# A change to a kernel

A Trainium2 kernel in raw Bass. Each change is traced through the code before it is run; then its result is given, and at the end why.

## The inputs

From the reference program:

~~~python
kernel_name = 'mk_gnn_preln_d4_gnn_r32_6e287a'
~~~

The reference program's inputs, by name, type and shape:

~~~text
x: float32 [3125, 256]
src: int32 [50000]
dst: int32 [50000]
edge_attr_64: float32 [50000, 64]
L0_gnn_W1: float32 [256, 256]
L0_gnn_b1: float32 [256]
L0_gnn_W2: float32 [256, 256]
L0_gnn_att_src: float32 [256]
L0_gnn_att_dst: float32 [256]
L0_gnn_b2: float32 [256]
L1_gnn_W1: float32 [64, 256]
L1_gnn_b1: float32 [256]
L1_gnn_W2: float32 [256, 256]
L1_gnn_b2: float32 [256]
L1_gnn_U1: float32 [512, 256]
L1_gnn_c1: float32 [256]
L1_gnn_U2: float32 [256, 256]
L1_gnn_c2: float32 [256]
L2_gnn_W_msg: float32 [512, 256]
L2_gnn_b_msg: float32 [256]
L2_gnn_W_upd: float32 [512, 256]
L2_gnn_b_upd: float32 [256]
L2_gnn_gamma: float32 [256]
L2_gnn_beta: float32 [256]
L3_gnn_W: float32 [256, 256]
L3_gnn_att_src: float32 [8, 32]
L3_gnn_att_dst: float32 [8, 32]
L3_gnn_bias: float32 [256]
L3_gnn_ln_gamma: float32 [256]
L3_gnn_ln_beta: float32 [256]
~~~

## The kernel

This version passes the check below. Parts that the changes do not touch are left out, as marked.

~~~python
import concourse.bass as bass
from concourse import mybir
from concourse.alu_op_type import AluOpType as ALU
from contextlib import ExitStack, contextmanager
FP32 = mybir.dt.float32
BF16 = mybir.dt.bfloat16
I32 = mybir.dt.int32
ACT = mybir.ActivationFunctionType
X_AXIS = mybir.AxisListType.X
P = 128
N = 3125
E = 50000
D = 256
HEADS = 8
RBF = 64
REAL_TILES = -(-N // P)
NT = REAL_TILES + 1
PAIRS = NT // 2
GROUP = 8
ROUND = 2 * GROUP
STEPS = -(-(E // P + REAL_TILES) // ROUND) * ROUND
# ... lines 22 to 35 left out
TW = D + HEADS
GW = D + 2 * HEADS
# ... lines 38 to 41 left out
class Ordered:
    def __init__(self, engine, semaphore):
        self.engine, self.semaphore, self.base, self.n = engine, semaphore, 0, 0
    def done(self, instruction):
        instruction.then_inc(self.semaphore, 1)
        self.n += 1
        self.engine.wait_ge(self.semaphore, self.base + self.n)
    def start(self, instruction):
        instruction.then_inc(self.semaphore, 1)
        self.n += 1
    @contextmanager
    def loop(self, low, high, per):
        start = self.base + self.n
        with self.engine.Fori(low, high) as it:
            self.base, self.n = start + (it - low) * per, 0
            yield it
            assert self.n == per, (self.n, per)
        self.base, self.n = start + (high - low) * per, 0
def gnn_four_layers(nc, x, src, dst, edge_attr, g1_w, g1_b, g2_w, g2_as, g2_ad, g2_b,
# ... lines 61 to 64 left out
    with ctx:
        def sb(name, shape, dt=FP32):
            return ctx.enter_context(nc.sbuf_tensor(name, shape, dt))
        def sem(name):
            return ctx.enter_context(nc.semaphore(name))
# ... lines 70 to 77 left out
        table_gate = dram("table_gate", (NT * P, D))
        table_msg = dram("table_msg", (NT * P, D))
        table_heads = dram("table_heads", (NT * P, TW))
        X = sb("X", [P, NT, D])
        acc = sb("acc", [P, NT, GW])
        H = sb("H", [P, NT, TW])
        HT = sb("HT", [P, NT, 2, P])
        Q = sb("Q", [P, NT * D])
        G = sb("G", [P, ROUND, GW])
# ... lines 87 to 92 left out
        w_c = sb("w_c", [P, 2, D + 2])
# ... lines 94 to 100 left out
        b_add = sb("b_add", [P, D])
        gam_msg = sb("gam_msg", [P, D])
        gam_heads = sb("gam_heads", [P, D])
# ... lines 104 to 107 left out
        parts_gate = sb("parts_gate", [3, D], BF16)
        ones_bf = sb("ones_bf", [3, P], BF16)
# ... lines 110 to 125 left out
        stats = sb("stats", [P, NT, 6])
        mean2 = sb("mean2", [P, NT])
        gap = sb("gap", [P, NT])
        var = sb("var", [P, NT])
# ... lines 130 to 137 left out
        banks = [PS[:, i, :] for i in range(8)]
# ... lines 139 to 170 left out
        G_b = [G[:, 0:GROUP, :], G[:, GROUP:ROUND, :], G_more[:, 0:GROUP, :], G_more[:, GROUP:ROUND, :]]
# ... lines 172 to 178 left out
        hidden = [Q[:, 2048 + b * 1024:3072 + b * 1024].rearrange("p (h e) -> p h e", h=2) for b in range(2)]
# ... lines 180 to 183 left out
        pads_set = sem("pads_set")
        consts = sem("consts")
        x_in = sem("x_in")
        edges_in = sem("edges_in")
        weights_in = sem("weights_in")
        rbf_copied = sem("rbf_copied")
        codes = sem("codes")
        codes_T = sem("codes_T")
        hist_oh = sem("hist_oh")
        hist_mm = sem("hist_mm")
        hist_add = sem("hist_add")
        counts = sem("counts")
        totals = sem("totals")
        deg_ready = sem("deg_ready")
        dinv_ready = sem("dinv_ready")
        tiles_known = sem("tiles_known")
        steps_known = sem("steps_known")
        steps_out = sem("steps_out")
        steps_in = sem("steps_in")
        shift_ready = sem("shift_ready")
        shifted = sem("shifted")
        slots_copied = sem("slots_copied")
        slots_ready = sem("slots_ready")
        seg_ready = sem("seg_ready")
        seg_T = sem("seg_T")
        seg_rows_ready = sem("seg_rows_ready")
        seg_stored = sem("seg_stored")
        seg_back = sem("seg_back")
        reset_ready = sem("reset_ready")
        reset_stored = sem("reset_stored")
        first_T = sem("first_T")
        first_ready = sem("first_ready")
        pe_go = sem("pe_go")
        dve_seq = sem("dve_seq")
# ... lines 218 to 223 stand in the diff
                if after is not None:
                    self.made = after.made
                    self.totals = {k: totals.get(k, 0) + after.totals.get(k, 0) for k in totals | after.totals}
            def __call__(self, what):
                if what not in self.made:
                    self.made[what] = sem(f"{self.name}_{what}")
                return self.made[what]
            def at(self, what, count):
                return self(what), self.totals.get(what, 0) + count
        norm = {"var": 1, "std": 1, "rstd": 1}
        pair_wise = {"tr": 4 * PAIRS, "ht": PAIRS, "mm": 4 * PAIRS, "row": NT, "stored": 16 * PAIRS}
        n0 = Phase("n0")
        n1 = Phase("n1", n0, norm | {"h": NT, "tr": 4 * PAIRS, "mm": 4 * PAIRS, "out": NT, "stored": 16 * PAIRS})
# ... lines 237 to 243 stand in the diff
        g0 = Phase("g0")
        g1 = Phase("g1")
        four = {f"rows{b}": 16 * 4 * ROUNDS for b in range(4)}
        four |= {"idx_ready": 4 * ROUNDS, "onehot": STEPS, "mm": STEPS, "added": STEPS}
        g2 = Phase("g2", g0, four)
        g3 = Phase("g3", g2, four)
        eight = {f"rows{b}": 16 * GROUP * TURNS for b in range(LIVE)} | {f"reset{b}": 16 * ROUNDS for b in range(2)}
        eight |= {k: STEPS for k in ("onehot", "mm", "added", "oh_tr", "ad_mm", "as_tr")}
        eight |= {k: 2 * ROUNDS for k in ("idx_ready", "ad_copy", "small", "rho_in", "rho_ex", "rho", "rho_mm", "rescale")}
        eight |= {k: 4 * ROUNDS for k in ("oh_evac", "scan", "ex")}
        eight |= {"max_tr": (GROUP + 1) * 2 * ROUNDS}
        g4 = Phase("g4", g1, eight)
        REST = 16 * (2 + 1 + 1 + 7 + 1 + 2 + 1 + 3)
        gate = Phase("gate")
        prep = Phase("prep")
        def step_values(engine_type, row, start, count, top):
            return nc.values_load_multi_w_load_instructions(step_row[0:1, row, bass.ds(start, count)],
                                                            engines=[engine_type], min_val=0, max_val=top,
                                                            skip_runtime_bounds_check_because=
                                                            "the step table is worked out on the chip within its bounds")[1]
        def rounds(engine, body, count):
            body(0, True, False)
            with engine.Fori(1, count - 1) as it:
                body(it, False, False)
            body(count - 1, False, True)
# ... lines 269 to 280 stand in the diff
            seq.done(nc.vector.scalar_tensor_tensor(out=var[:, :], in0=var[:, :], scalar=1.0 / D, in1=gap[:, :],
                                                    op0=ALU.mult, op1=ALU.add))
            nc.vector.tensor_scalar(var[:, :], var[:, :], EPS, None, ALU.add).then_inc(ph("var"), 1)
            seq.engine.wait_ge(*ph.at("std", 1))
            seq.done(nc.vector.reciprocal(rstd[:, :], nmr[:, :]))
            nc.vector.scalar_tensor_tensor(out=nmr[:, :], in0=mean2[:, :], scalar=-0.5, in1=rstd[:, :],
                                           op0=ALU.mult, op1=ALU.mult).then_inc(ph("rstd"), 1)
        def norm_sqrt(act, ph):
            act.wait_ge(*ph.at("var", 1))
            nc.scalar.activation(nmr[:, :], var[:, :], ACT.Sqrt).then_inc(ph("std"), 1)
        def norm_relu_rows(act, ph):
            def pair(it, first_pair):
                for k in range(2):
                    if not first_pair:
                        act.wait_ge(*ph.at("tr", 4 * it - 2 + 2 * k))
                    t = 2 * it + k
                    nc.scalar.activation(rows[:, k:k + 1, :], X[:, bass.ds(t, 1), :], ACT.Relu,
                                         bias=nmr[:, bass.ds(t, 1)], scale=rstd[:, bass.ds(t, 1)]).then_inc(ph("h"), 1)
            act.wait_ge(*ph.at("rstd", 1))
            pair(0, True)
            with act.Fori(1, PAIRS) as it:
                pair(it, False)
        @block.sync
        def _(sp):
# ... lines 305 to 313 left out
            sp.dma_start(X[:, 0:N // P, :], x[0:full, :].rearrange("(t p) d -> p t d", p=P)).then_inc(x_in, 16)
            sp.dma_start(X[0:N - full, N // P, :], x[full:N, :]).then_inc(x_in, 16)
# ... lines 316 to 320 left out
            sp.dma_start(w_c[:, :, 0:D], blocks(g2_w)).then_inc(prep("w_in"), 16)
            sp.dma_start(w_heads[:, :, 0:D], blocks(a_w)).then_inc(prep("w_in"), 16)
            for i, v in enumerate((g2_as, g2_ad, a_as.rearrange("h c -> (h c)"), a_ad.rearrange("h c -> (h c)"))):
                sp.dma_start(att_vec[:, i, :], everywhere(v)).then_inc(prep("w_in"), 16)
# ... lines 325 to 345 left out
            def store_rows(ph, ready, table, rows_t, width):
                with sp.Fori(0, PAIRS) as it:
                    sp.wait_ge(*ph.at(ready, 2 * it + 2))
                    sp.dma_start(table[bass.ds(it * 2 * P, 2 * P), :].rearrange("(t p) d -> p t d", p=P),
                                 rows_t[:, bass.ds(2 * it, 2), 0:width]).then_inc(ph("stored"), 16)
            store_rows(n0, "out", table_gcn, acc, D)
            sp.wait_ge(*n0.at("mm", 4 * PAIRS))
            sp.dma_start(w_b[:, :, :], blocks(e_u2)).then_inc(rest, 16)
            sp.wait_ge(prep("gate_parts"), 1)
            for i in range(3):
                sp.dma_start(parts_gate[i:i + 1, :], part_gate[:, i, :]).then_inc(rest, 16)
# ... lines 357 to 359 left out
            sp.dma_start(slot_rows[1:STEPS * P + 1].rearrange("(q p e) -> p q e", p=ROWS, e=P), seg_rows).then_inc(seg_stored, 16)
            sp.dma_start(slot_rows[0:1].rearrange("(o e) -> o e", o=1), edge_pad[:, 0:1]).then_inc(seg_stored, 16)
            sp.wait_ge(seg_stored, 32)
            sp.dma_start(prev_rows, slot_rows[0:STEPS * P].rearrange("(q p e) -> p q e", p=ROWS, e=P)).then_inc(seg_back, 16)
            sp.wait_ge(reset_ready, 1)
            sp.dma_start(reset_rows[0:STEPS * P].rearrange("(q p e) -> p q e", p=ROWS, e=P), prev_rows).then_inc(reset_stored, 16)
            sp.dma_start(reset_rows[STEPS * P:STEPS * P + P].rearrange("(o e) -> o e", o=1), edge_pad[:, :]).then_inc(reset_stored, 16)
            sp.wait_ge(reset_stored, 32)
            def reset_loads(ph, heads):
                def one(it, b, reused):
                    if reused:
# ... lines 371 to 379 left out
            store_rows(n1, "row", table_gat, H, D + 1)
            reset_loads(g1, 1)
            sp.wait_ge(*n1.at("mm", 4 * PAIRS))
            sp.dma_start(w_c[:, :, 0:D], blocks(e_w2)).then_inc(gate("w_in"), 16)
            store_rows(n2, "xrow", table_gate, H, D)
            sp.wait_ge(rbf_copied, 48)
            def rbf_round(it, first_round):
                e0 = step_values(mybir.EngineType.SP, 1, ROUND * it, ROUND, E)
                for k in range(ROUND):
                    if not first_round:
                        sp.wait_ge(gate("rbf_T"), ROUND * (it - 1) + k + 1)
                    sp.dma_start(rbf_rows[:, k, :], rbf_pad[bass.ds(e0[k], P), :]).then_inc(gate(f"rbf{k // 4}"), 16)
# ... lines 392 to 403 stand in the diff
            full = N // P
            with sp.Fori(0, full // 2) as it:
                sp.wait_ge(*n5.at("xrow", 2 * it + 2))
                sp.dma_start(out[bass.ds(it * 2 * P, 2 * P), :].rearrange("(t p) d -> p t d", p=P),
                             X[:, bass.ds(2 * it, 2), :]).then_inc(out_stored, 16)
            sp.wait_ge(*n5.at("xrow", full + 1))
            sp.dma_start(out[full * P:N, :], X[0:N - full * P, full, :]).then_inc(out_stored, 16)
            sp.wait_ge(out_stored, 16 * (full // 2 + 1))
        @block.gpsimd
        def _(pool):
# ... lines 414 to 416 left out
            pool.memset(X[:, N // P:NT, :], 0.0).then_inc(pads_set, 1)
# ... lines 418 to 420 left out
            pool.memset(ones_bf[:, :], 1.0).then_inc(consts, 1)
            seq.done(pool.memset(ident[:, :], 0.0))
            pool.affine_select(out=ident[:, :], in_=ident[:, :], compare_op=ALU.not_equal, fill=1.0,
                               base=0, pattern=[[-1, P]], channel_multiplier=1).then_inc(consts, 1)
            pool.iota(iota_row[:, :], pattern=[[1, P]], base=0, channel_multiplier=0,
                      allow_small_or_imprecise_dtypes=True).then_inc(consts, 1)
            pool.iota(iota_bf[:, :], pattern=[[1, P]], base=0, channel_multiplier=0,
                      allow_small_or_imprecise_dtypes=True).then_inc(consts, 1)
# ... lines 429 to 436 stand in the diff
                            pool.wait_ge(*ph.at("mm", per * (turns * (it - 1) + b + 1)))
                        pool.tensor_copy(idx[:, b * per:(b + 1) * per],
                                         srcI[:, bass.ds(per * (turns * it + b), per)]).then_inc(ph("idx_ready"), 1)
                        pool.wait_ge(*ph.at("idx_ready", turns * it + b + 1))
                        pool.sem_inc(ph("go"), 1)
                        for k in range(per):
                            pool.indirect_dma_start(
# ... lines 444 to 449 stand in the diff
            fours = [G[:, 4 * q:4 * q + 4, :] for q in range(4)]
# ... lines 451 to 468 stand in the diff
            act.wait_ge(deg_ready, 1)
            nc.scalar.activation(dinv[:, :], tb[:, 2, :], ACT.Sqrt).then_inc(dinv_ready, 1)
            norm_sqrt(act, n0)
            norm_relu_rows(act, n0)
            def evac_transposed(ph, func, first_done=0):
                def pair(it, first_pair, last_pair):
                    if not first_pair:
                        act.wait_ge(*ph.at("mm", 4 * it))
                    act.wait_ge(*ph.at("tr", 4 * it + 4))
                    nc.scalar.activation(HTs.rearrange("p a b c -> p (a b c)"), banks[3], func).then_inc(ph("ht"), 1)
                return pair
            def attention_node_rows(ph, func, heads, rows_of):
                evac = evac_transposed(ph, func)
                def pair(it, first_pair, last_pair):
                    if rows_of is not None:
                        rows_of(it, first_pair)
                    evac(it, first_pair, last_pair)
                    for k in range(2):
                        act.wait_ge(*ph.at("mm", 4 * it + 2 * k + 2))
                        nc.scalar.activation(H[:, bass.ds(2 * it + k, 1), 0:D + heads],
                                             banks[4 + k][:, 0:D + heads].unsqueeze(1), ACT.Copy).then_inc(ph("row"), 1)
                rounds(act, pair, PAIRS)
            def attention_phase(ph, heads):
# ... lines 492 to 504 left out
                def scales(g, b, low, high):
                    for k in range(low, high):
                        nc.scalar.activation(G_b[b][:, k, 0:D], G_b[b][:, k, 0:D], ACT.Identity,
                                             scale=G_b[b][:, k, D:D + 1]).then_inc(ph("act_scaled"), 1)
# ... lines 509 to 530 left out
            def rows_pair(ph, consumed):
                def pair(it, first_pair, last_pair):
                    for k in range(2):
                        if not first_pair:
                            act.wait_ge(*ph.at("tr", 4 * it - 2 + 2 * k))
                            if consumed:
                                act.wait_ge(*ph.at("xrow", 2 * it - 1 + k))
                        t = 2 * it + k
                        nc.scalar.activation(rows[:, k:k + 1, :], X[:, bass.ds(t, 1), :], ACT.Relu,
                                             bias=nmr[:, bass.ds(t, 1)], scale=rstd[:, bass.ds(t, 1)]).then_inc(ph("h"), 1)
                return pair
            def keep_pair(ph):
                def pair(it):
                    act.wait_ge(*ph.at("tr", 4 * it + 4))
                    nc.scalar.activation(HT[:, bass.ds(2 * it, 2), :, :].rearrange("p a b c -> p a (b c)"),
                                         banks[3].rearrange("p (a c) -> p a c", a=2), ACT.Copy).then_inc(ph("ht"), 1)
# ... lines 547 to 649 left out
        def _(pe):
# ... lines 651 to 741 left out
            def attention_phase(ph, heads, scores):
# ... lines 743 to 809 left out
                rounds(pe, turn, TURNS)
            pe.wait_ge(prep("w_ready"), 2)
            node_products(n1, w_c, D + 2, "agg", ("row", "nd"))
            attention_phase(g1, 1, n1.at("nd", NT))
            def n2_pair(it, first_pair, last_pair):
                pe.wait_ge(*n2.at("h", 2 * it + 2))
                if not first_pair:
                    pe.wait_ge(*n2.at("ht", it))
                for k in range(2):
                    for c in range(2):
                        nc.tensor.transpose(banks[3][:, (2 * k + c) * P:(2 * k + c + 1) * P],
                                            rows[:, k, c * P:(c + 1) * P], ident[:, :]).then_inc(n2("tr"), 1)
            rounds(pe, n2_pair, PAIRS)
            pe.wait_ge(prep("rest_in"), REST)
            pe.wait_ge(gate("w_in"), 16)
            def rbf_T(it, q, j, reused):
                pe.wait_ge(gate(f"rbf{q}"), 64 * (it + 1))
                if reused:
                    pe.wait_ge(gate("cols"), j)
                pe.sem_inc(pe_go, 1)
                for k in range(4):
                    nc.tensor.transpose(banks[0][0:RBF, k * P:(k + 1) * P], rbf_rows[:, 4 * q + k, :],
                                        ident[:, :]).then_inc(gate("rbf_T"), 1)
            def hid_mm(j, q, reused):
                pe.wait_ge(gate("cols"), j + 1)
                for h in range(2):
                    if reused:
# ... lines 837 to 852 stand in the diff
            def gate_round(it, first_round, last_round):
                for q in range(4):
                    j = 4 * it + q
                    if not (last_round and q >= 2):
# ... lines 857 to 867 stand in the diff
            for k in range(4):
                scatter(ROUNDS - 1, 12 + k, g2, False)
            def n3_pair(it, first_pair, last_pair):
                pe.wait_ge(*n3.at("agg", it + 1))
                if not first_pair:
                    pe.wait_ge(*n3.at("ht", it))
                for k in range(2):
                    for c in range(2):
                        nc.tensor.transpose(banks[3][:, (2 * k + c) * P:(2 * k + c + 1) * P],
                                            rows[:, k, c * P:(c + 1) * P], ident[:, :]).then_inc(n3("tr"), 1)
                pe.wait_ge(*n3.at("ht", it + 1))
                for h in range(2):
                    if not first_pair:
                        pe.wait_ge(*n3.at("act", 2 * it - 1 + h))
                    for c in range(4):
                        moving = (HT[:, bass.ds(2 * it, 2), c, :] if c < 2 else HTs[:, :, c - 2, :])
                        nc.tensor.matmul(banks[1 + h][:, 0:2 * P], w_a[:, c, h * P:(h + 1) * P], moving,
                                         start=c == 0, stop=c == 3).then_inc(n3("hid"), 1)
                pe.wait_ge(*n3.at("act", 2 * it + 2))
                for k in range(2):
                    if not first_pair:
                        pe.wait_ge(*n3.at("out", 2 * it - 1 + k))
                    for h in range(2):
                        nc.tensor.matmul(banks[4 + k][:, 0:D], upd_T[:, h, k * P:(k + 1) * P], w_b[:, h, :],
                                         start=h == 0, stop=h == 1).then_inc(n3("mm"), 1)
            rounds(pe, n3_pair, PAIRS)
            node_products(n3b, w_msg, 2 * D, "h", ("row", "out"))
            def msg_T(j, q, reused):
                pe.wait_ge(*g3.at("onehot", 4 * j + 4))
                if reused:
                    pe.wait_ge(*g3.at("oh_evac", j))
                for k in range(4):
                    nc.tensor.transpose(banks[2][:, k * P:(k + 1) * P], onehot[:, (4 * q + k) % ROUND, :],
                                        ident[:, :]).then_inc(g3("oh_tr"), 1)
            def msg_q(j, q, tile_of, reused):
                pe.wait_ge(*g3.at("oh_evac", j + 1))
                for k in range(4):
                    if reused and k % 2 == 0:
                        pe.wait_ge(*g3.at("sum", 2 * j - 1 + k // 2))
                    nc.tensor.matmul(banks[k // 2][:, (k % 2) * D:(k % 2 + 1) * D], onehotT_msg[:, 4 * q + k, :],
                                     Q[:, bass.ds(tile_of[4 * q + k] * D, D)], start=True, stop=True).then_inc(g3("qmm"), 1)
            msg_T(0, 0, False)
            def msg_round(it, first_round, last_round):
                tile_of = step_values(mybir.EngineType.PE, 0, ROUND * it, ROUND, NT - 1)
                for q in range(4):
# ... lines 913 to 916 left out
                    if not (first_round and q == 0):
                        back = (q - 1) % 4
# ... lines 919 to 946 left out
        def _(dve):
# ... lines 948 to 1087 left out
            nc.vector.tensor_scalar(prev_rows, seg_rows, -BIG, None, ALU.mult).then_inc(reset_ready, 1)
            dve.wait_ge(first_T, QS)
            nc.vector.tensor_copy(first[:, :], banks[1][:, 0:STEPS]).then_inc(first_ready, 1)
# ... lines 1091 to 1093 left out
            def tiles_of(step0, count):
                return step_values(mybir.EngineType.DVE, 0, step0, count, NT - 1)
            def add_step(ph, step, k, reg, width, very_first):
                dve.wait_ge(*ph.at("mm", step + 1))
                if not very_first:
                    dve.wait_ge(*ph.at("added", step))
                nc.vector.tensor_tensor(acc[:, bass.ds(reg, 1), 0:width], acc[:, bass.ds(reg, 1), 0:width],
                                        banks[4 + k % 2][:, 0:width].unsqueeze(1), ALU.add).then_inc(ph("added"), 1)
            for k in range(ROUND):
                make_onehot(0, k, g0)
            def gcn_round(it, first_round, last_round):
                regs = tiles_of(ROUND * it, ROUND)
                for k in range(ROUND):
                    add_step(g0, ROUND * it + k, k, regs[k], D, first_round and k == 0)
                    if not last_round:
                        make_onehot(it + 1, k, g0)
            rounds(dve, gcn_round, ROUNDS)
            dve.wait_ge(*g0.at("added", STEPS))
            def score_columns(ph, heads, it, k):
                dve.wait_ge(*ph.at("row", 2 * it + k + 1))
                nc.vector.tensor_copy(nd[:, bass.ds(2 * it + k, 1), 0:2 * heads],
                                      banks[4 + k][:, D:D + 2 * heads].unsqueeze(1)).then_inc(ph("nd"), 1)
            dve.wait_ge(prep("rest_in"), REST)
            def n1_pair(it, first_pair, last_pair):
                for k in range(2):
                    if not first_pair:
                        dve.wait_ge(*n1.at("tr", 4 * it - 2 + 2 * k))
                    t = 2 * it + k
                    nc.vector.scalar_tensor_tensor(out=rows[:, k:k + 1, :], in0=acc[:, bass.ds(t, 1), 0:D],
                                                   scalar=dinv[:, bass.ds(t, 1)], in1=b_gcn[:, :].unsqueeze(1),
                                                   op0=ALU.mult, op1=ALU.add).then_inc(n1("agg"), 1)
                for k in range(2):
                    score_columns(n1, 1, it, k)
# ... lines 1127 to 1133 stand in the diff
                ade = att[:, 0:16 * GROUP].rearrange("p (k c) -> p k c", k=GROUP)
                asd, add_ = ade[:, :, 0:heads], ade[:, :, heads:w]
                top = att[:, 128:128 + n].rearrange("p (k h) -> p k h", k=GROUP)
                z = att[:, 192:192 + 3 * n].rearrange("p (a k h) -> p a k h", a=3, k=GROUP)
                zf = att[:, 192:192 + 3 * n]
                expo = att[:, 384:384 + 2 * n].rearrange("p (a k h) -> p a k h", a=2, k=GROUP)
                ex1 = att[:, 512:512 + n].rearrange("p (k h) -> p k h", k=GROUP)
# ... lines 1141 to 1145 left out
                def scans(turn_of, g, b, reused):
# ... lines 1147 to 1149 left out
                    if reused:
# ... lines 1151 to 1158 left out
                def adds(g, b, regs, first_group, last_groups):
# ... lines 1160 to 1212 left out
                def turn(it, first_turn, last_turn):
                    for b in range(LIVE):
# ... lines 1215 to 1220 left out
                        regs = tiles_of(GROUP * g, GROUP)
# ... lines 1222 to 1228 left out
                dve.wait_ge(*ph.at("added", STEPS))
            def attention_end(heads):
# ... lines 1231 to 1233 left out
                seq.done(nc.vector.tensor_tensor(ws, acc[:, :, D + heads:D + 2 * heads],
                                                 lonely[:, :].unsqueeze(2).broadcast_to([P, NT, heads]), ALU.add))
                seq.done(nc.vector.scalar_tensor_tensor(out=dn, in0=acc[:, :, D:D + heads], scalar=1e-16, in1=ws,
                                                        op0=ALU.add, op1=ALU.add))
                seq.done(nc.vector.reciprocal(dn, dn))
                seq.done(nc.vector.tensor_tensor(ws, ws, dn, ALU.mult))
                wide = [P, NT, heads, D // heads]
                seq.done(nc.vector.tensor_tensor(num, num, dn.unsqueeze(3).broadcast_to(wide), ALU.mult))
                seq.done(nc.vector.tensor_tensor(own, own, ws.unsqueeze(3).broadcast_to(wide), ALU.mult))
                seq.done(nc.vector.tensor_tensor(num, num, own, ALU.add))
            def on_tiles(row):
                return row[:, :].unsqueeze(1).broadcast_to([P, NT, D])
            attention_phase(g1, 1)
            attention_end(1)
            seq.done(nc.vector.tensor_tensor(acc[:, :, 0:D], acc[:, :, 0:D], on_tiles(b_gat), ALU.add))
            seq.done(nc.vector.scalar_tensor_tensor(out=X[:, :, :], in0=acc[:, :, 0:D], scalar=0.0, in1=X[:, :, :],
                                                    op0=ALU.max, op1=ALU.add))
            norm_stats(seq, X, n2)
            def n2_pair(it, first_pair, last_pair):
                for k in range(2):
                    t = 2 * it + k
                    dve.wait_ge(*n2.at("h", t + 1))
                    nc.vector.tensor_scalar(H[:, bass.ds(t, 1), 0:D], rows[:, k:k + 1, :], 0.5, None, ALU.mult).then_inc(n2("half"), 1)
                    nc.vector.tensor_tensor(X[:, bass.ds(t, 1), :], X[:, bass.ds(t, 1), :], rows[:, k:k + 1, :],
# ... lines 1258 to 1265 stand in the diff
                    nc.vector.tensor_scalar(onehot[:, kk, :], iota_row[:, :], dloc[:, bass.ds(4 * j + k, 1)], None,
                                            ALU.is_equal).then_inc(ph("onehot"), 1)
            def four_adds(ph, j, back, regs, very_first):
                for k in range(4):
                    add_step(ph, 4 * j + k, k, regs[k], D, very_first and k == 0)
            four_onehots(g2, 0, 0)
            four_onehots(g2, 1, 1)
            def gate_round(it, first_round, last_round):
                for q in range(4):
                    j = 4 * it + q
# ... lines 1276 to 1289 stand in the diff
            def n3_copy(it, first_pair):
# ... lines 1291 to 1297 stand in the diff
                    n3_copy(it + 1, False)
                for k in range(2):
                    t = 2 * it + k
                    dve.wait_ge(*n3.at("mm", 4 * it + 2 * k + 2))
                    nc.vector.tensor_tensor(X[:, bass.ds(t, 1), :], X[:, bass.ds(t, 1), :],
                                            banks[4 + k][:, 0:D].unsqueeze(1), ALU.add).then_inc(n3("out"), 1)
            rounds(dve, n3_pair, PAIRS)
            dve.wait_ge(*n3.at("out", NT))
            norm_stats(seq, X, n3b)
            def n3b_pair(it, first_pair, last_pair):
                for k in range(2):
                    t = 2 * it + k
                    dve.wait_ge(*n3b.at("row", t + 1))
                    nc.vector.tensor_tensor(Q[:, bass.ds(t * D, D)], banks[4 + k][:, D:2 * D], b_msg[:, :],
                                            ALU.add).then_inc(n3b("out"), 1)
                dve.wait_ge(*n3b.at("ht", it + 1))
                nc.vector.tensor_copy(HT[:, bass.ds(2 * it, 2), :, :].rearrange("p a b c -> p a (b c)"),
                                      HTs.rearrange("p a b c -> p a (b c)")).then_inc(n3b("kept"), 1)
# ... lines 1316 to 1324 stand in the diff
                for q in range(4):
                    j = 4 * it + q
                    if not (last_round and q >= 2):
                        four_onehots(g3, j + 2, q + 2)
                    dve.wait_ge(*g3.at(f"rows{q}", 64 * (it + 1)))
                    for k in (0, 2):
                        dve.wait_ge(*g3.at("qmm", 4 * j + k + 2))
                        r = G[:, 4 * q + k:4 * q + k + 2, 0:D]
                        nc.vector.tensor_tensor(r, r, banks[k // 2].rearrange("p (k d) -> p k d", k=2),
                                                ALU.add).then_inc(g3("sum"), 1)
                    if not (first_round and q == 0):
                        regs = tiles_of(4 * j - 4, 4)
                        four_adds(g3, j - 1, 0, regs, first_round and q == 1)
# ... lines 1338 to 1344 stand in the diff
                    dve.wait_ge(*n4.at("tr", 4 * it))
                nc.vector.tensor_copy(G[:, 0:2, 0:D], acc[:, bass.ds(2 * it, 2), 0:D]).then_inc(n4("agg"), 1)
            n4_copy(0, True)
            def n4_pair(it, first_pair, last_pair):
                if not last_pair:
                    n4_copy(it + 1, False)
                for k in range(2):
                    t = 2 * it + k
                    dve.wait_ge(*n4.at("row", t + 1))
                    nc.vector.bn_stats(stats[:, bass.ds(t, 1), :].rearrange("p a c -> p (a c)"),
                                       H[:, bass.ds(t, 1), 0:D].rearrange("p a c -> p (a c)")).then_inc(n4("stats"), 1)
            rounds(dve, n4_pair, PAIRS)
# ... lines 1357 to 1376 stand in the diff
                for k in range(2):
# ... lines 1378 to 1390 stand in the diff
        'L1_gnn_c2', 'L2_gnn_W_msg', 'L2_gnn_b_msg', 'L2_gnn_W_upd', 'L2_gnn_b_upd', 'L2_gnn_gamma', 'L2_gnn_beta',
        'L3_gnn_W', 'L3_gnn_att_src', 'L3_gnn_att_dst', 'L3_gnn_bias', 'L3_gnn_ln_gamma', 'L3_gnn_ln_beta']
def kernel(**inputs):
    import numpy as _np
    import concourse.bacc as _bacc
    from concourse import mybir as _mybir
# ... lines 1397 to 1407 left out
~~~

## The check

Each version is built for the chip and then run in the instruction-level simulator with its race detector on. The run must end, and the outputs must be finite and agree with the reference within bounds. A version can fail by a data race, a semaphore race, a deadlock, NaN or inf, wrong values, a read of memory that it has not written, or a refusal by the build. The simulator fills memory that was never written with NaN and refuses most reads of bytes that still belong to an earlier tile. The race detector takes semaphore waits and drains, with what follows from them, as order. Queue order serves between TensorE's matmuls and transposes, except in the row-tile case below; on another engine it does not order a compute instruction's write after an earlier compute instruction's read, whatever the distance. It also counts as data races, when nothing orders them, two engines on one PSUM bank and 32-partition quadrant, reads included; two matmuls from different row tiles of one tiling mode into one bank and quadrant; and two Pool instructions in which different Q7 cores both read or both write the same 16 partitions, the cores being counted from each operand's start partition. A wait on an engine's compute instruction covers its earlier compute instructions. Most reads of SBUF or PSUM bytes last written under another tensor's name are refused, padding included.

## Change 1, to the kernel above

~~~diff
--- before.py
+++ after.py
@@ -218,6 +218,8 @@
         pool_seq = sem("pool_seq")
         act_seq = sem("act_seq")
         out_stored = sem("out_stored")
+        acc_cleared = sem("acc_cleared")
+        bias_added = sem("bias_added")
         class Phase:
             def __init__(self, name, after=None, totals=None):
                 self.name, self.made, self.totals = name, {}, {}
@@ -237,7 +239,7 @@
         n2 = Phase("n2", n1, pair_wise | {"agg": NT, "nd": NT})
         n3 = Phase("n3", n2, norm | {"h": NT, "tr": 4 * PAIRS, "ht": PAIRS, "xrow": NT, "stored": 16 * PAIRS})
         n3b = Phase("n3b", n3, {"agg": PAIRS, "tr": 4 * PAIRS, "ht": PAIRS, "mm": 4 * PAIRS, "out": NT, "w_in": 32})
-        n4 = Phase("n4", n3b, norm | pair_wise | {"h": NT, "out": NT})
+        n4 = Phase("n4", n3b, norm | pair_wise | {"h": NT, "out": NT, "xrow": NT, "gamma": NT})
         n4b = Phase("n4b", n4, norm | {"agg": PAIRS, "tr": 4 * PAIRS, "ht": 2 * PAIRS, "mm": 10 * PAIRS, "row": NT,
                                        "normed": NT, "w_in": 16})
         n5 = Phase("n5", n4b, norm | pair_wise | {"h": NT, "nd": NT})
@@ -269,12 +271,13 @@
         def norm_stats(seq, src_t, ph):
             with seq.loop(0, PAIRS, 2) as it:
                 for k in range(2):
-                    seq.done(nc.vector.bn_stats(stats[:, bass.ds(2 * it + k, 1), :].rearrange("p a c -> p (a c)"),
-                                                src_t[:, bass.ds(2 * it + k, 1), 0:D].rearrange("p a c -> p (a c)")))
+                    seq.start(nc.vector.bn_stats(stats[:, bass.ds(2 * it + k, 1), :].rearrange("p a c -> p (a c)"),
+                                                 src_t[:, bass.ds(2 * it + k, 1), 0:D].rearrange("p a c -> p (a c)")))
+            seq.engine.wait_ge(seq.semaphore, seq.base + seq.n)
             norm_scales(seq, ph)
         def norm_scales(seq, ph):
-            seq.done(nc.vector.tensor_tensor(mean2[:, :], stats[:, :, 1], stats[:, :, 4], ALU.add))
-            seq.done(nc.vector.tensor_tensor(gap[:, :], stats[:, :, 1], stats[:, :, 4], ALU.subtract))
+            seq.start(nc.vector.tensor_tensor(mean2[:, :], stats[:, :, 1], stats[:, :, 4], ALU.add))
+            seq.start(nc.vector.tensor_tensor(gap[:, :], stats[:, :, 1], stats[:, :, 4], ALU.subtract))
             seq.done(nc.vector.tensor_tensor(var[:, :], stats[:, :, 2], stats[:, :, 5], ALU.add))
             seq.done(nc.vector.scalar_tensor_tensor(out=gap[:, :], in0=gap[:, :], scalar=0.25, in1=gap[:, :],
                                                     op0=ALU.mult, op1=ALU.mult))
@@ -392,12 +395,12 @@
             rbf_round(0, True)
             with sp.Fori(1, ROUNDS) as it:
                 rbf_round(it, False)
-            sp.wait_ge(gate("added"), 1)
+            sp.wait_ge(bias_added, NT)
             sp.dma_start(b_add[:, :], everywhere(m_beta)).then_inc(n3("w_in"), 16)
             sp.wait_ge(*n3.at("hid", 8 * PAIRS))
             sp.dma_start(w_a[:, :, :], blocks(m_wu)).then_inc(n3("w_in"), 16)
             store_rows(n3b, "row", table_msg, H, D)
-            sp.wait_ge(*n3b.at("added", 1))
+            sp.wait_ge(bias_added, 2 * NT)
             sp.dma_start(b_add[:, :], everywhere(a_beta)).then_inc(n4("w_in"), 16)
             store_rows(n4b, "row", table_heads, H, TW)
             reset_loads(g4, HEADS)
@@ -429,8 +432,9 @@
             pool.iota(diff[:, :], pattern=[[1, P]], base=0, channel_multiplier=-1,
                       allow_small_or_imprecise_dtypes=True).then_inc(consts, 1)
             pool.iota(step_i[:, :], pattern=[[ROWS, QS]], base=0, channel_multiplier=1).then_inc(consts, 1)
-            def gather_rounds(ph, table, width, per, places):
+            def gather_rounds(ph, table, width, per, places, biased=False):
                 turns = len(places)
+                tiles = NT * per * turns // STEPS
                 def turn(it, first_turn):
                     for b, place in enumerate(places):
                         if not first_turn:
@@ -444,6 +448,10 @@
                                 out=place[:, k, 0:width], out_offset=None, in_=table,
                                 in_offset=bass.IndirectOffsetOnAxis(ap=idx[:, b * per + k:b * per + k + 1], axis=0)
                             ).then_inc(ph(f"rows{b}"), 16)
+                    if biased:
+                        for k in range(tiles):
+                            pool.tensor_tensor(X[:, bass.ds(tiles * it + k, 1), :], X[:, bass.ds(tiles * it + k, 1), :],
+                                               b_add[:, :].unsqueeze(1), ALU.add).then_inc(bias_added, 1)
                 turn(0, True)
                 with pool.Fori(1, STEPS // (per * turns)) as it:
                     turn(it, False)
@@ -451,18 +459,32 @@
             pool.wait_ge(*n0.at("stored", 16 * PAIRS))
             pool.wait_ge(slots_ready, 1)
             gather_rounds(g0, table_gcn, D, 4, fours)
+            pool.wait_ge(*n1.at("agg", NT))
+            pool.memset(acc[:, :, :], 0.0).then_inc(acc_cleared, 1)
             pool.wait_ge(*g0.at("mm", STEPS))
             pool.wait_ge(*n1.at("stored", 16 * PAIRS))
             gather_rounds(g1, table_gat, D + 1, GROUP, G_b)
+            pool.wait_ge(*n2.at("var", 1))
+            pool.memset(acc[:, :, 0:D], 0.0).then_inc(acc_cleared, 1)
             pool.wait_ge(*g1.at("mm", STEPS))
+            pool.wait_ge(*n2.at("xrow", NT))
             pool.wait_ge(*n2.at("stored", 16 * PAIRS))
-            gather_rounds(g2, table_gate, D, 4, fours)
+            pool.wait_ge(prep("rest_in"), REST)
+            gather_rounds(g2, table_gate, D, 4, fours, True)
+            pool.wait_ge(*n3.at("agg", PAIRS))
+            pool.memset(acc[:, :, 0:D], 0.0).then_inc(acc_cleared, 1)
             pool.wait_ge(*g2.at("mm", STEPS))
+            pool.wait_ge(*n3.at("w_in", 32))
+            pool.wait_ge(*n3b.at("h", NT))
             pool.wait_ge(*n3b.at("stored", 16 * PAIRS))
-            gather_rounds(g3, table_msg, D, 4, fours)
+            gather_rounds(g3, table_msg, D, 4, fours, True)
+            pool.wait_ge(*n4.at("agg", PAIRS))
+            pool.memset(acc[:, :, :], 0.0).then_inc(acc_cleared, 1)
             pool.wait_ge(*g3.at("mm", STEPS))
+            pool.wait_ge(*n4.at("w_in", 16))
+            pool.wait_ge(*n4b.at("h", NT))
             pool.wait_ge(*n4b.at("stored", 16 * PAIRS))
-            gather_rounds(g4, table_heads, TW, GROUP, G_b)
+            gather_rounds(g4, table_heads, TW, GROUP, G_b, True)
         @block.scalar
         def _(act):
             seq = Ordered(act, act_seq)
@@ -837,16 +859,14 @@
                         pe.wait_ge(gate("hid"), 2 * j - 1 + h)
                     nc.tensor.matmul(banks[2 + h], w_rbf[:, h * P:(h + 1) * P], rbf_cols[q % 2],
                                      start=True, stop=True).then_inc(gate("hid_mm"), 1)
-            def gate_mm(j, q, reused):
-                pe.wait_ge(gate("hid"), 2 * j + 2)
-                for k in range(4):
-                    if reused or k >= 2:
-                        pe.wait_ge(gate("gate"), 4 * j + k - 1)
-                    for h in range(2):
-                        nc.tensor.matmul(banks[6 + k % 2][:, 0:D], hidden[q % 2][:, h, k * P:(k + 1) * P],
-                                         w_c[:, h, 0:D], start=h == 0, stop=False)
-                    nc.tensor.matmul(banks[6 + k % 2][:, 0:D], ones_bf[:, :], parts_gate[:, :],
-                                     start=False, stop=True).then_inc(gate("gate_mm"), 1)
+            def gate_mm(j, q, k, reused):
+                if reused or k >= 2:
+                    pe.wait_ge(gate("gate"), 4 * j + k - 1)
+                for h in range(2):
+                    nc.tensor.matmul(banks[6 + k % 2][:, 0:D], hidden[q % 2][:, h, k * P:(k + 1) * P],
+                                     w_c[:, h, 0:D], start=h == 0, stop=False)
+                nc.tensor.matmul(banks[6 + k % 2][:, 0:D], ones_bf[:, :], parts_gate[:, :],
+                                 start=False, stop=True).then_inc(gate("gate_mm"), 1)
             rbf_T(0, 0, 0, False)
             rbf_T(0, 1, 1, True)
             hid_mm(0, 0, False)
@@ -857,11 +877,13 @@
                         rbf_T(it + (q + 2) // 4, (q + 2) % 4, j + 2, True)
                     if not (last_round and q == 3):
                         hid_mm(j + 1, q + 1, True)
-                    gate_mm(j, q, not (first_round and q == 0))
-                    if not (first_round and q == 0):
-                        back = (q - 1) % 4
-                        pe.wait_ge(gate("gated"), 4 * j)
-                        for k in range(4):
+                    pe.wait_ge(gate("hid"), 2 * j + 2)
+                    for k in range(4):
+                        gate_mm(j, q, k, not (first_round and q == 0))
+                        if not (first_round and q == 0):
+                            back = (q - 1) % 4
+                            if k == 0:
+                                pe.wait_ge(gate("gated"), 4 * j)
                             scatter(it if q else it - 1, 4 * back + k, g2, first_round and q == 1)
             rounds(pe, gate_round, ROUNDS)
             pe.wait_ge(gate("gated"), STEPS)
@@ -1127,7 +1149,7 @@
             rounds(dve, n1_pair, PAIRS)
             dve.wait_ge(*n1.at("agg", NT))
             dve.wait_ge(*n1.at("nd", NT))
-            seq.done(nc.vector.memset(acc[:, :, :], 0.0))
+            dve.wait_ge(acc_cleared, 1)
             def attention_phase(ph, heads):
                 w = 2 * heads
                 n = heads * GROUP
@@ -1258,8 +1280,7 @@
                                             ALU.add).then_inc(n2("xrow"), 1)
             rounds(dve, n2_pair, PAIRS)
             dve.wait_ge(*n2.at("xrow", NT))
-            nc.vector.tensor_tensor(X[:, :, :], X[:, :, :], on_tiles(b_add), ALU.add).then_inc(gate("added"), 1)
-            seq.done(nc.vector.memset(acc[:, :, 0:D], 0.0))
+            dve.wait_ge(acc_cleared, 2)
             def four_onehots(ph, j, q):
                 for k in range(4):
                     kk = (4 * q + k) % ROUND
@@ -1276,14 +1297,15 @@
                     if not (last_round and q >= 2):
                         four_onehots(g2, j + 2, q + 2)
                     dve.wait_ge(*g2.at(f"rows{q}", 64 * (it + 1)))
+                    if not (first_round and q == 0):
+                        regs = tiles_of(4 * j - 4, 4)
                     for k in range(4):
                         dve.wait_ge(gate("gate"), 4 * j + k + 1)
                         r = G[:, 4 * q + k, 0:D]
                         nc.vector.scalar_tensor_tensor(out=r, in0=gates[q % 2][:, k, :], scalar=1.0, in1=r,
                                                        op0=ALU.add, op1=ALU.mult).then_inc(gate("gated"), 1)
-                    if not (first_round and q == 0):
-                        regs = tiles_of(4 * j - 4, 4)
-                        four_adds(g2, j - 1, 0, regs, first_round and q == 1)
+                        if not (first_round and q == 0):
+                            add_step(g2, 4 * j - 4 + k, k, regs[k], D, first_round and q == 1 and k == 0)
             rounds(dve, gate_round, ROUNDS)
             four_adds(g2, STEPS // 4 - 1, 0, tiles_of(STEPS - 4, 4), False)
             dve.wait_ge(*g2.at("added", STEPS))
@@ -1291,7 +1313,7 @@
                 if not first_pair:
                     dve.wait_ge(*n3.at("tr", 4 * it))
                 nc.vector.tensor_copy(rows[:, :, :], acc[:, bass.ds(2 * it, 2), 0:D]).then_inc(n3("agg"), 1)
-            dve.wait_ge(gate("added"), 1)
+            dve.wait_ge(bias_added, NT)
             n3_copy(0, True)
             def n3_pair(it, first_pair, last_pair):
                 if not last_pair:
@@ -1316,9 +1338,7 @@
             rounds(dve, n3b_pair, PAIRS)
             dve.wait_ge(*n3b.at("out", NT))
             dve.wait_ge(*n3b.at("kept", PAIRS))
-            dve.wait_ge(*n3.at("w_in", 32))
-            nc.vector.tensor_tensor(X[:, :, :], X[:, :, :], on_tiles(b_add), ALU.add).then_inc(n3b("added"), 1)
-            seq.done(nc.vector.memset(acc[:, :, 0:D], 0.0))
+            dve.wait_ge(acc_cleared, 3)
             four_onehots(g3, 0, 0)
             four_onehots(g3, 1, 1)
             def msg_round(it, first_round, last_round):
@@ -1338,7 +1358,7 @@
             rounds(dve, msg_round, ROUNDS)
             four_adds(g3, STEPS // 4 - 1, 0, tiles_of(STEPS - 4, 4), False)
             dve.wait_ge(*g3.at("added", STEPS))
-            dve.wait_ge(*n3b.at("added", 1))
+            dve.wait_ge(bias_added, 2 * NT)
             dve.wait_ge(*g3.at("mm", STEPS))
             def n4_copy(it, first_pair):
                 if not first_pair:
@@ -1357,20 +1377,23 @@
             dve.wait_ge(*n4.at("stats", NT))
             norm_scales(seq, n4)
             def scaled_add(ph, t_in):
-                with seq.loop(0, PAIRS, 4) as it:
+                gamma = (gam_msg if ph is n4 else gam_heads)[:, :].unsqueeze(1)
+                def add_(t):
+                    nc.vector.tensor_tensor(X[:, bass.ds(t, 1), :], X[:, bass.ds(t, 1), :],
+                                            t_in[:, bass.ds(t, 1), 0:D], ALU.add).then_inc(ph("xrow"), 1)
+                def pair(it, first_pair, last_pair):
                     for k in range(2):
                         t = 2 * it + k
                         dve.wait_ge(*ph.at("normed", t + 1))
-                        seq.done(nc.vector.tensor_tensor(t_in[:, bass.ds(t, 1), 0:D], t_in[:, bass.ds(t, 1), 0:D],
-                                                         (gam_msg if ph is n4 else gam_heads)[:, :].unsqueeze(1), ALU.mult))
-                        if ph is n4:
-                            seq.done(nc.vector.tensor_tensor(X[:, bass.ds(t, 1), :], X[:, bass.ds(t, 1), :],
-                                                             t_in[:, bass.ds(t, 1), 0:D], ALU.add))
-                        else:
-                            ins = nc.vector.tensor_tensor(X[:, bass.ds(t, 1), :], X[:, bass.ds(t, 1), :],
-                                                          t_in[:, bass.ds(t, 1), 0:D], ALU.add)
-                            seq.done(ins)
-                            dve.sem_inc(ph("xrow"), 1)
+                        nc.vector.tensor_tensor(t_in[:, bass.ds(t, 1), 0:D], t_in[:, bass.ds(t, 1), 0:D],
+                                                gamma, ALU.mult).then_inc(ph("gamma"), 1)
+                        if not (first_pair and k == 0):
+                            dve.wait_ge(*ph.at("gamma", t))
+                            add_(t - 1)
+                rounds(dve, pair, PAIRS)
+                dve.wait_ge(*ph.at("gamma", NT))
+                add_(NT - 1)
+                dve.wait_ge(*ph.at("xrow", NT))
             scaled_add(n4, H)
             norm_stats(seq, X, n4b)
             def n4b_pair(it, first_pair, last_pair):
@@ -1378,13 +1401,12 @@
                     score_columns(n4b, HEADS, it, k)
             rounds(dve, n4b_pair, PAIRS)
             dve.wait_ge(*n4b.at("nd", NT))
-            dve.wait_ge(*n4.at("w_in", 16))
-            seq.done(nc.vector.tensor_tensor(X[:, :, :], X[:, :, :], on_tiles(b_add), ALU.add))
-            seq.done(nc.vector.memset(acc[:, :, :], 0.0))
+            dve.wait_ge(acc_cleared, 4)
             attention_phase(g4, HEADS)
             attention_end(HEADS)
             seq.done(nc.vector.tensor_tensor(acc[:, :, 0:D], acc[:, :, 0:D], on_tiles(b_heads), ALU.add))
             norm_stats(seq, acc, n5)
+            dve.wait_ge(bias_added, 3 * NT)
             scaled_add(n5, acc)
 _INS = ['x', 'src', 'dst', 'edge_attr_64', 'L0_gnn_W1', 'L0_gnn_b1', 'L0_gnn_W2', 'L0_gnn_att_src', 'L0_gnn_att_dst',
         'L0_gnn_b2', 'L1_gnn_W1', 'L1_gnn_b1', 'L1_gnn_W2', 'L1_gnn_b2', 'L1_gnn_U1', 'L1_gnn_c1', 'L1_gnn_U2',
~~~

### Trace

1. The hunks in order.
 - Two semaphores are added: `acc_cleared` and `bias_added`.
 - `n4 = Phase("n4", n3b, ...)` gains `"xrow": NT, "gamma": NT`.
 - `norm_stats` and `norm_scales` use `seq.start` where `seq.done` stood, with one wait after the loop; `stats`, `mean2` and `gap` are touched.
 - SP waits on `bias_added` at NT and 2*NT before it reloads `b_add`.
 - `gather_rounds` gains `biased`: Pool adds `b_add` to tiles of `X`.
 - Pool gains four memsets of `acc`, with waits on `agg`, `var`, `xrow`, `h`, `w_in` and `rest_in`.
 - `gate_mm` on PE becomes one k at a time, with scatters between (banks 4 to 7).
 - DVE loses its own memsets and bias adds and waits on `acc_cleared` 1 to 4 and `bias_added`.
 - The gate round on DVE interleaves `gated` with `add_step`.
 - `scaled_add` is pipelined by one tile with counters `gamma` and `xrow`.

2. Constants. N = 3125 gives REAL_TILES 25, NT 26, PAIRS 13. E // P = 390, and 390 + 25 = 415 rounds up to STEPS = 416. For `fours`, `tiles = 26*4*4//416` = 1 and there are 416/16 = 26 trips. For `G_b`, `tiles = 26*8*4//416` = 2 with 13 trips. Either way tiles 0 to 25 are each added once, so a biased phase raises `bias_added` by 26. The totals 26, 52 and 78 agree with the waits NT, 2*NT and 3*NT.

3. Does `norm_stats` lose an order? Each trip starts two `bn_stats` into separate columns; `self.n` reaches 2, so the assert holds. After the loop `base` is start + 26, and `wait_ge(seq.semaphore, seq.base + seq.n)` covers all 26. In `norm_scales`, `mean2` and `gap` write different tensors, and the `done` on `var` waits for a count that includes both before `gap` is read. This closes.

4. Do the Pool memsets of `acc` meet readers or writers?
 - First: `n1.at("agg", NT)` follows every DVE read of `acc` in `n1_pair`; DVE adds in g1 only after `acc_cleared` 1.
 - Second: `n2.at("var", 1)` is raised inside `norm_stats(seq, X, n2)`, whose waits cover the earlier DVE add that reads `acc` into `X`.
 - Third: `n3.at("agg", PAIRS)` follows the copies out of `acc`.
 - Fourth: `n4.at("agg", PAIRS)` likewise.
 The destination is SBUF, which Pool may write. No open pair appears in the printed lines.

5. Does Pool's bias add meet another access to `X`? For g2, `n2.at("xrow", NT)` puts it after the DVE adds, and DVE waits `bias_added` NT before n3. For g3, `n3b.at("h", NT)` puts it after ACT's reads of `X`, and DVE waits 2*NT before n4. For g4, `n4b.at("h", NT)` and the final 3*NT do the same. `b_add` is read after `REST`, `n3.w_in` 32 and `n4.w_in` 16, and SP's reload waits for the adds that read the old contents. Both operands start at partition 0, so each Q7 core keeps to its own 16 partitions.

6. Can the interleaved gate rounds cycle? For j = 1, PE issues `gate_mm` k = 0, waits `gated` 4, which DVE gave in j = 0, and scatters step 0. DVE waits `gate` 5, raises `gated` 5, then adds step 0 after `mm` 1. For k = 2, PE needs `gate` 4j + 1, which ACT gives from an earlier `gate_mm`. DVE's add of step 4j-4+k comes after the scatter that PE issues after `gate_mm` k, and neither side waits on a later k. The last block is drained by `four_adds` and the four scatters after the loop. No cycle shows.

7. The counter bases. `at` returns `self.totals.get(what, 0) + count`, and `totals` given to a phase is added at construction. Which phase do those totals describe? `n1` is given `out` and `stored`, which n0 produces. `n3` is given `xrow`, which `n2_pair` increments. `n4b` is given `"normed": NT`, and `scaled_add(n4, H)` waits `ph.at("normed", t + 1)` in phase n4. So a totals dict holds what the predecessor did, and n4's dict describes n3b.

8. What then are the bases in n4? `gamma` is 0 + 26 = 26. For `xrow`, n3 carries 26 from n2, and n4 adds another 26, giving 52. The printed n3 and n3b code on DVE increments `agg`, `out` and `kept`, with no `xrow`. `gamma` is a new name; its only increment stands in `scaled_add`, which the diff prints whole.

9. Run `scaled_add(n4, H)` by hand. The `rounds` call makes `pair(0, True, False)`.
 - k = 0, t = 0: wait `normed` 1, multiply, `gamma` becomes 1. `first_pair and k == 0` holds, so no add.
 - k = 1, t = 1: wait `normed` 2, multiply, `gamma` becomes 2. Then `dve.wait_ge(*ph.at("gamma", t))` waits for 26 + 1 = 27.
 Can another instruction lift it? Only DVE increments `gamma`, and the next increment is behind this wait on the same queue. The value stays at 2. Intended was a wait for 1.

10. Does a value from an earlier phase help? `scaled_add(n4, H)` is the first call; `scaled_add(n5, acc)` comes after it, so the semaphore starts at 0 here. The entries would suit the n5 call, whose base must include 26 from n4, but the printed dict also counts them for n4 itself. DVE therefore never reaches `norm_stats(seq, X, n4b)`; ACT waits for `n4b` `var` or `rstd`, PE for rows, SP for `row`, and Pool for `n4b.at("h", NT)`. Everything stops.

11. Weighing. The Pool accesses to `X` and `acc` are each ordered by a named wait, and nothing earlier in the run was found faulty. The wait for 27 against a value of 2 is certain on every schedule. The forecast is that the run stops in `scaled_add` of n4 with DVE waiting for ever.

Verdict before the run: it deadlocks (chance of passing: 3 in 100).

### Result

The version deadlocked.

~~~text
DeadlockException: Deadlock detected!
simulate(): machine quiescent with 36 timeline(s) still parked — deadlock:
  core 0 I-14521: parked on SemWait { wait: SyncWait { sync_type: semaphore, id: 218, ant_name: Some("n4_gamma"), wait_mode: sem_ge_imm, wait_value: Some(27), wait_reg: None }, receive_overhead_ns: 7 }
  core 0 I-1545: parked on SemWait { wait: SyncWait { sync_type: semaphore, id: 174, ant_name: Some("n3b_h"), wait_mode: sem_ge_imm, wait_value: Some(104), wait_reg: None }, receive_overhead_ns: 8 }
  core 0 I-17060: parked on SemWait { wait: SyncWait { sync_type: semaphore, id: 145, ant_name: Some("n1_row"), wait_mode: sem_ge_reg, wait_value: None, wait_reg: Some("SP_tmp_545") }, receive_overhead_ns: 0 }
  core 0 I-2936: parked on SemWait { wait: SyncWait { sync_type: semaphore, id: 173, ant_name: Some("n2_var"), wait_mode: sem_ge_imm, wait_value: Some(5), wait_reg: None }, receive_overhead_ns: 8 }
[cut]
~~~

## Trying a fix

Steps 7 to 9 found it: the parked wait for 27 on `n4_gamma` is n4's base of 26 plus 1. The entries `"xrow": NT, "gamma": NT` describe n4's own work, so they belong in n4b's totals; n4's `xrow` base has the same slip.

~~~diff
--- before.py
+++ after.py
@@ -240,6 +240,7 @@
         n3 = Phase("n3", n2, norm | {"h": NT, "tr": 4 * PAIRS, "ht": PAIRS, "xrow": NT, "stored": 16 * PAIRS})
         n3b = Phase("n3b", n3, {"agg": PAIRS, "tr": 4 * PAIRS, "ht": PAIRS, "mm": 4 * PAIRS, "out": NT, "w_in": 32})
-        n4 = Phase("n4", n3b, norm | pair_wise | {"h": NT, "out": NT, "xrow": NT, "gamma": NT})
+        n4 = Phase("n4", n3b, norm | pair_wise | {"h": NT, "out": NT})
         n4b = Phase("n4b", n4, norm | {"agg": PAIRS, "tr": 4 * PAIRS, "ht": 2 * PAIRS, "mm": 10 * PAIRS, "row": NT,
+                                       "xrow": NT, "gamma": NT,
                                        "normed": NT, "w_in": 16})
         n5 = Phase("n5", n4b, norm | pair_wise | {"h": NT, "nd": NT})
~~~

In n4 the `gamma` base becomes 0 and the `xrow` base 26, so the waits end at 26 and 52, which the DVE instructions reach. n5 still inherits 26 and 52 through n4b, as its increments and SP's output waits need. The g4 bias adds and the n5 tail now run for the first time and could show a hidden race; their printed waits order them. Chance of passing: 88 in 100.

The patched version passed the check.

The run confirms the cause: with both entries on `n4b` the check passes, and every wait of `scaled_add` is met in n4 and in n5; the patched version was not run on a chip. `scaled_add` also waits for `normed`, whose increments stand in left-out lines; for those waits the pass in the simulator is the only evidence. The patch cures the fault and gives up nothing of the change: the one-tile pipelining, the Pool memsets and the bias adds all stay. The printed phases show no other place to mend.

## Why change 1 failed

The deciding rule is in `Phase`: the dict handed to a phase is added to its predecessor's totals, so it must count what the predecessor did, not what the phase itself will do. Before the change, `scaled_add` in n4 waited for its own instructions only through `seq.done`, whose `Ordered` object keeps its own count, and neither `n4` nor `n4b` needed an entry for these counters. A chip would hang too: the hang guide of the Trainium skill counts unsatisfiable semaphore waits as a cause.

The trace in hindsight. The forecast was right, and steps 7 to 9 decided it. Step 8 worked out the `xrow` base of 52 but did not follow it to the wait at the end of `scaled_add`, which would have asked for 52 + 26 = 78 where 52 is reached. That second stop comes later in the same function; the patched version, with base 26, lacks it.

Step 6 rested on ACT's gate code and on PE's `scatter`, which are left out. The failing run passed the gate rounds to reach n4, so that doubt is settled for the simulator. Steps 4 and 5, on Pool's accesses to `acc` and `X`, are borne out by the patched version there.

To carry over. When a change adds a counter, or new increments of one, to phases that share semaphores through carried-over totals, check which phase each totals entry describes, and compute the waits on the counter in every phase that uses it against the increments that can come before them.
